# A change to a kernel

A Trainium2 kernel in raw Bass. Each change is traced through the code before it is run; then its result is given, and at the end why.

## The inputs

From the reference program:

~~~python
kernel_name = 'mk_conv_preact_d4_conv_nhwc768_r4_ed9d26'
~~~

The reference program's inputs, by name, type and shape:

~~~text
x: float32 [2, 48, 48, 192]
L0_conv_registers: float32 [16, 192]
L0_conv_qkv_w: float32 [576, 192]
L0_conv_qkv_b: float32 [576]
L0_conv_out_w: float32 [192, 192]
L0_conv_out_b: float32 [192]
L1_conv_in_proj_w: float32 [192, 192]
L1_conv_conv_w: float32 [96, 1, 3, 3]
L1_conv_conv_b: float32 [96]
L1_conv_x_proj_w: float32 [4, 44, 96]
L1_conv_dt_projs_w: float32 [4, 96, 12]
L1_conv_dt_projs_b: float32 [4, 96]
L1_conv_A_logs: float32 [384, 16]
L1_conv_Ds: float32 [384]
L1_conv_out_norm_g: float32 [96]
L1_conv_out_norm_b: float32 [96]
L1_conv_out_proj_w: float32 [192, 96]
L2_conv_in_proj_w: float32 [192, 192]
L2_conv_conv_w: float32 [96, 1, 3, 3]
L2_conv_conv_b: float32 [96]
L2_conv_x_proj_w: float32 [4, 44, 96]
L2_conv_dt_projs_w: float32 [4, 96, 12]
L2_conv_dt_projs_b: float32 [4, 96]
L2_conv_A_logs: float32 [384, 16]
L2_conv_Ds: float32 [384]
L2_conv_out_norm_g: float32 [96]
L2_conv_out_norm_b: float32 [96]
L2_conv_out_proj_w: float32 [192, 96]
L3_conv_qkv_w: float32 [192, 576]
L3_conv_qkv_b: float32 [576]
L3_conv_proj_w: float32 [192, 192]
L3_conv_proj_b: float32 [192]
L3_conv_rel_pos_h: float32 [31, 16]
L3_conv_rel_pos_w: float32 [31, 16]
~~~

## The kernel

This version passes the check below. Parts that the changes do not touch are left out, as marked.

~~~python
from contextlib import ExitStack
import numpy as np
import concourse.bass as bass
from concourse import mybir
F32 = mybir.dt.float32
F16 = mybir.dt.float16
BF16 = mybir.dt.bfloat16
ALU = mybir.AluOpType
ACT = mybir.ActivationFunctionType
AX_X = mybir.AxisListType.X
B, H, W, C = 2, 48, 48, 192
L = H * W
TOK = B * L
CP, CC = 96, 2
# ... lines 15 to 19 left out
CH = 512
LCH = [(s, min(CH, L - s)) for s in range(0, L, CH)]
# ... lines 22 to 31 left out
DI, NS, DT_R, ND = 96, 16, 12, 4
# ... lines 33 to 40 left out
A_MOST, DT_LEAST = 2.0 ** 115, 2.0 ** -109
class Chain:
    def __init__(self, eng, sem, base=0):
        self.eng, self.sem, self.base, self.n = eng, sem, base, 0
    def __call__(self, ins):
        self.n += 1
        ins.then_inc(self.sem, 1)
        self.eng.wait_ge(self.sem, self.base + self.n)
class Scope:
    def __init__(self, nc, name):
        self.nc, self.name, self.stack, self.sems = nc, name, ExitStack(), []
# ... lines 52 to 58 left out
    def sb(self, name, shape, dtype=F32):
        return self.stack.enter_context(self.nc.sbuf_tensor(f"{self.name}_{name}", shape, dtype))
    def ps(self, name, shape, dtype=F32):
        return self.stack.enter_context(self.nc.psum_tensor(f"{self.name}_{name}", shape, dtype))
    def sem(self, name):
        self.sems.append(self.nc.alloc_semaphore(f"{self.name}_{name}"))
        return self.sems[-1]
    def block(self):
        return self.nc.Block()
def group_norm(nc, name, X, XN, group_mean, load=None):
# ... lines 69 to 79 left out
        loaded = s.sem("loaded")
# ... lines 81 to 84 left out
        parts = [(c, b) for c in range(CC) for b in range(B)]
# ... lines 86 to 88 left out
                def _(sp):
                    load(sp, loaded)
# ... lines 91 to 123 left out
            def _(pe):
                pe.wait_ge(channel_ready, 1)
                pe.matmul(gm_ps[:, 0:CC * B], group_mean[:, :], mv[:, :, 0], start=True, stop=True)\
                  .then_inc(gm_ready, 1)
                pe.wait_ge(spread_ready, 1)
                pe.matmul(gv_ps[:, 0:CC * B], group_mean[:, :], spread[:], start=True, stop=True)\
                  .then_inc(gv_ready, 1)
            @block.scalar
            def _(act):
                act.wait_ge(var_ready, 1)
                act.activation(sd[:], sd[:], ACT.Sqrt).then_inc(sd_ready, 1)
                act.wait_ge(affine_ready, 1)
                for n, (c, b) in enumerate(parts):
                    if n % 2 == 0:
                        act.activation(XN[:, c, b * L:(b + 1) * L], X[:, c, b * L:(b + 1) * L],
                                       ACT.Identity, scale=rstd[:, n:n + 1], bias=shift[:, n:n + 1])\
                           .then_inc(xn_act, 1)
                act.wait_ge(xn_act, 2)
# ... lines 142 to 146 left out
        loaded, ready, added, stored = (s.sem(n) for n in ("loaded", "ready", "added", "stored"))
# ... lines 148 to 179 left out
            def _(dve):
                for n, (m, at, w) in enumerate(jobs):
                    dve.wait_ge(ready, n + 1)
                    x = X[:, m, at:at + w]
                    if bias_dram is not None:
                        dve.scalar_tensor_tensor(x, acc[n % 4][:, 0:w], b_sb[:, m:m + 1], x,
                                                 ALU.add, ALU.add).then_inc(added, 1)
                    else:
                        dve.tensor_tensor(x, acc[n % 4][:, 0:w], x, ALU.add).then_inc(added, 1)
                dve.wait_ge(added, len(jobs))
def qk_projection(nc, name, XN, wT, bias_dram, homes, regs=None, q_keep=None, early=(),
                  patches=False, copies=2):
# ... lines 192 to 198 left out
        hi = s.sb("hi", [CP, 2, LK], F16)
        lo = s.sb("lo", [CP, 2, LK], F16)
        acc = [s.ps(f"acc{i}", [CP, CH]) for i in range(4)]
        loaded, ready, valued, rounded, split = (
            s.sem(n) for n in ("loaded", "ready", "valued", "rounded", "split"))
        stored = [s.sem(f"stored{i}") for i in range(2)]
# ... lines 205 to 275 left out
            def _(act):
                for n, (slot, q, c, b, at, w, _) in enumerate(jobs):
                    act.wait_ge(valued, n + 1)
                    if slot >= 2:
                        act.wait_ge(stored[slot % 2], 16 * copies * (slot // 2))
                    act.activation(stored_order(n, hi[:, slot % 2, at:at + w]), home(n, value(n)), ACT.Copy)\
                       .then_inc(rounded, 1)
def v_projection(nc, name, XN, wT, bias_dram, V, regs=None):
    with Scope(nc, name) as s:
        w_sb = s.sb("w", [CP, CC, C])
        bias = s.sb("bias", [128, C])
        r_sb = s.sb("r", [CP, CC, NREG])
        acc = [s.ps(f"acc{i}", [128, CH]) for i in range(4)]
        loaded, ready, done = s.sem("loaded"), s.sem("ready"), s.sem("done")
# ... lines 290 to 293 left out
            def _(sp):
                sp.dma_start(w_sb[:], wT.rearrange("(k p) n -> p k n", p=CP)[:, :, 2 * C:3 * C]).then_inc(loaded, 16)
                sp.dma_start(bias[:], bias_dram[2 * C:3 * C].rearrange("(a n) -> a n", a=1).to_broadcast([128, C]))\
                  .then_inc(loaded, 16)
                if regs is not None:
                    sp.dma_start(r_sb[:], regs.rearrange("(k p) n -> p k n", p=CP)).then_inc(loaded, 16)
                sp.wait_ge(loaded, n_loads)
            @block.tensor
            def _(pe):
                pe.wait_ge(loaded, n_loads)
                for n, (tile, rows) in enumerate(jobs):
                    if n >= 4:
                        pe.wait_ge(done, n - 3)
                    for k in range(CC):
                        src = XN[:, k, tile * 128:(tile + 1) * 128] if rows == 128 else r_sb[:, k, :]
                        mm = pe.matmul(acc[n % 4][0:rows, 0:C], src, w_sb[:, k, :], start=k == 0, stop=k == CC - 1)
                    mm.then_inc(ready, 1)
            @block.vector
            def _(dve):
                dve.wait_ge(loaded, n_loads)
                for n, (tile, rows) in enumerate(jobs):
                    dve.wait_ge(ready, n + 1)
                    dve.tensor_tensor(V[0:rows, tile, :, 0:HD], acc[n % 4][0:rows, 0:C].rearrange("p (h d) -> p h d", d=HD),
                                      bias[0:rows, :].rearrange("p (h d) -> p h d", d=HD), ALU.add)\
                       .then_inc(done, 1)
                dve.wait_ge(done, len(jobs))
# ... lines 320 to 327 left out
def layer0_attention(nc, parts_dram, V, mask_d, eye_bf_d, eye, o_dram, sum_dram):
    HPB = 4
    UP = NPT
    U = 2 * UP
# ... lines 332 to 337 left out
    LEAD = U
    JB = NH // HPB
    LOADS, STORES = 6 * 16, 8 * 16
    with Scope(nc, "l0a") as s:
# ... lines 342 to 353 left out
        consts, ones_set, cleared = s.sem("consts"), s.sem("ones_set"), s.sem("cleared")
        loaded = [s.sem(f"loaded{i}") for i in range(HPB)]
        v_ready = [s.sem(f"v_ready{i}") for i in range(HPB)]
        stored = [s.sem(f"stored{i}") for i in range(2)]
        scored, maxed, exped, evac_dve, evac_act, summed, o_taken = (
            s.sem(n) for n in ("scored", "maxed", "exped", "evac_dve", "evac_act", "summed", "o_taken"))
        turned = [s.sem(f"turned{x}") for x in range(2)]
        def lead(eng, *sems):
            for x in sems:
                eng.sem_inc(x, LEAD)
        def unit(u):
            pair, v = divmod(u, UP)
            return 2 * pair + v % 2, 2 * (v // 2)
# ... lines 367 to 369 left out
        with s.block() as block:
# ... lines 371 to 493 left out
            def _(act):
                lead(act, exped, evac_act)
                def exps(i, u):
# ... lines 497 to 499 left out
                    for x in range(2):
                        last = act.activation(P[:, u % 2, x, :], s_ps[u % 2][:, x, 0:WKR], ACT.Exp,
                                              bias=nmax[:, u % 2, x:x + 1])
                    last.then_inc(exped, 1)
                def take(i, u):
                    act.wait_ge(turned[1], i * U + u + 1 + LEAD)
                    act.wait_ge(summed, i * NQ + u // 2 - 1 + LEAD)
                    evacuate(lambda o, p: act.activation(o, p, ACT.Copy), u, 1).then_inc(evac_act, 1)
                with act.Fori(0, B * JB) as i:
                    for u in range(U + 1):
                        if u < U:
# ... lines 511 to 517 stand in the diff
    with Scope(nc, name) as s:
        w_sb = s.sb("w", [CP, CC, 2 * DI])
# ... lines 520 to 524 left out
        conv = s.sb("conv", [DI, B, L])
        e = s.sb("e", [DI, B, L])
        x_ps = [s.ps(f"x{i}", [DI, CH]) for i in range(3)]
        z_ps = [s.ps(f"zp{i}", [DI, CH]) for i in range(3)]
        c_ps = [s.ps(f"c{i}", [DI, CH]) for i in range(2)]
        loaded, padded, x_ready, placed, z_ready, z_moved, diag_made, taps_summed = (
# ... lines 531 to 536 stand in the diff
        strips = [(b, r) for b in range(B) for r in range(0, H, PH)]
# ... lines 538 to 540 left out
        UNIT = 2 * PH
# ... lines 542 to 544 left out
        with s.block() as block:
            @block.sync
            def _(sp):
                sp.dma_start(w_sb[:], t[pre + "in_wT"].rearrange("(k p) n -> p k n", p=CP)).then_inc(loaded, 16)
                sp.dma_start(cw[:], t[pre + "conv_w"]).then_inc(loaded, 16)
                sp.dma_start(cb[:], t[pre + "conv_b"]).then_inc(loaded, 16)
                for n, (b, r) in enumerate(strips):
# ... lines 552 to 559 stand in the diff
                def project(n, half, out, done):
                    b, r = strips[n]
                    at = b * L + r * W
                    for k in range(CC):
                        mm = pe.matmul(out[:, 0:STRIP], w_sb[:, k, half * DI:(half + 1) * DI],
                                       XN[:, k, at:at + STRIP], start=k == 0, stop=k == CC - 1)
                    mm.then_inc(done, 1)
# ... lines 567 to 571 left out
                for j, (b, r) in enumerate(PE_STRIPS):
# ... lines 573 to 579 left out
                    for k in range(9):
                        mm = pe.matmul(c_ps[j % 2][:, 0:STRIP].rearrange("p (h w) -> p h w", w=W), diag[:, k, :],
# ... lines 582 to 585 left out
            def _(pool):
                pool.memset(pad[:], 0.0).then_inc(padded, 1)
# ... lines 588 to 621 left out
            def _(dve):
# ... lines 623 to 627 left out
                for b, r in DVE_UNITS:
                    dve.wait_ge(placed, placed_for(b, r + UNIT))
                    c = image_of(conv[:, b, :])[:, r:r + UNIT, :]
                    for k in range(9):
                        src = pad[:, b, r + k // 3:r + k // 3 + UNIT, k % 3:k % 3 + W]
                        if k == 0:
                            link(dve.tensor_scalar(c, src, cw[:, 0:1], cb[:, 0:1], ALU.mult, ALU.add))
                        else:
                            link(dve.scalar_tensor_tensor(c, src, cw[:, k:k + 1], c, ALU.mult, ALU.add))
                    dve.sem_inc(tapped, 1)
                for b in range(B):
                    dve.wait_ge(exped, b + 1)
                    dve.tensor_scalar(e[:, b, :], e[:, b, :], 1.0, E_MOST, ALU.add, ALU.min).then_inc(raised, 1)
                for b in range(B):
# ... lines 642 to 850 stand in the diff
    TC = 768
# ... lines 852 to 860 left out
    with Scope(nc, name) as s:
        PICK = s.sb("pick", [DI, NG, 128], BF16)
        SUM = s.sb("sum", [128, NG, 32])
        EYE = s.sb("eye", [DI, DI])
        A = s.sb("a", [128, ND * NN])
# ... lines 866 to 872 left out
        S = s.sb("s", [128, NN, TC])
# ... lines 874 to 879 left out
        consts = s.sem("consts")
        loaded = [s.sem(f"loaded{i}") for i in range(2)]
        rep_loaded = [s.sem(f"rep_loaded{i}") for i in range(2)]
        a_capped, a_exped, a_turned = s.sem("a_capped"), s.sem("a_exped"), s.sem("a_turned")
        du_made, dt_made, exped, multiplied, du_copied, pool_multiplied = (
            s.sem(n) for n in ("du_made", "dt_made", "exped", "multiplied", "du_copied", "pool_multiplied"))
# ... lines 886 to 905 left out
        with s.block() as block:
# ... lines 907 to 1058 left out
            def _(pool):
# ... lines 1060 to 1069 left out
                for st in range(STEPS):
                    k, p, d, c, n = place(st)
                    pool.wait_ge(scanned, st + 1)
                    if st >= NSC:
                        pool.wait_ge(piece_summed, ((st - NSC) // NT + 1) * NT)
# ... lines 1075 to 1095 stand in the diff
        z_loaded = [s.sem(f"z_loaded{b}") for b in range(B)]
        consts, centre_made = s.sem("consts"), s.sem("centre_made")
        centred, kept, squared, varied, logged, rooted, scaled, done = (
            s.sem(n) for n in ("centred", "kept", "squared", "varied", "logged", "rooted", "scaled", "done"))
# ... lines 1100 to 1104 left out
        def piece(buf, n):
            b, at = jobs[n]
            return buf[:, b, at:at + STRIP]
        with s.block() as block:
            @block.sync
# ... lines 1110 to 1123 stand in the diff
                        pe.wait_ge(logged, n - 3)
                    pe.matmul(var_ps[n % 4][:, 0:STRIP], ones_mean[:], piece(y, n), start=True, stop=True)\
                      .then_inc(varied, 1)
                for n in range(NJ + LAG):
                    if n < NJ:
# ... lines 1129 to 1131 left out
                        if n >= 4:
                            pe.wait_ge(kept, n - 3)
# ... lines 1134 to 1140 stand in the diff
                        take_variance(n - LAG)
            @block.scalar
            def _(act):
                for b in range(B):
                    act.wait_ge(z_loaded[b], 16)
                    act.activation(e[:, b, :], z[:, b, :], ACT.Exp, scale=-1.0).then_inc(zexped, 1)
# ... lines 1147 to 1153 stand in the diff
                        act.activation(piece(y, n), piece(yc, n), ACT.Square).then_inc(squared, 1)
                    if n >= LAG:
                        act.wait_ge(varied, n - LAG + 1)
                        act.activation(piece(y, n - LAG), var_ps[(n - LAG) % 4][:, 0:STRIP], ACT.Ln, bias=eps[:, 0:1])\
                           .then_inc(logged, 1)
                for b in range(B):
                    act.wait_ge(zlogged, b + 1)
                    act.activation(e[:, b, :], e[:, b, :], ACT.Exp, scale=-1.0).then_inc(zsigmoid, 1)
                for n in range(NJ):
                    act.wait_ge(logged, n + 1)
                    act.activation(piece(y, n), piece(y, n), ACT.Exp, scale=-0.5).then_inc(rooted, 1)
            @block.vector
            def _(dve):
                def finish(n):
                    b, at = jobs[n]
                    dve.wait_ge(scaled, n + 1)
                    dve.wait_ge(zgated, b + 1)
                    dve.scalar_tensor_tensor(YG[:, 0, b * L + at:b * L + at + STRIP], piece(yc, n), bb[:, 0:1], piece(z, n),
# ... lines 1172 to 1178 stand in the diff
                for n in range(NJ):
                    dve.wait_ge(centred, n + 1)
                    dve.tensor_copy(piece(yc, n), acc[n % 4][:, 0:STRIP]).then_inc(kept, 1)
# ... lines 1182 to 1196 left out
    LEAD = 16
# ... lines 1198 to 1200 left out
        hi = [s.sb(f"hi{i}", [CP, B, L], F16) for i in range(2)]
        lo = [s.sb(f"lo{i}", [CP, B, L], F16) for i in range(2)]
        acc = [s.ps(f"acc{i}", [CP, CH]) for i in range(4)]
        loaded, relative, cleared, ready, rounded, split = (
            s.sem(n) for n in ("loaded", "relative", "cleared", "ready", "rounded", "split"))
        stored = [s.sem(f"stored{i}") for i in range(2)]
        rows = [(grp, kind) for grp in range(2) for kind in range(2)]
        NR = len(rows)
        STORES = 16 * 2 * B
# ... lines 1210 to 1212 left out
        def lead(eng, *sems):
            for x in sems:
                eng.sem_inc(x, LEAD)
# ... lines 1216 to 1248 left out
            def _(pool):
                for x in (hi, lo):
                    for b in range(B):
                        pool.memset(image(x[0], b)[:, RW:H, :], 0.0).then_inc(cleared, 1)
                        pool.memset(image(x[1], b)[:, :, RW:W], 0.0).then_inc(cleared, 1)
# ... lines 1254 to 1282 left out
            def _(dve):
                lead(dve, split)
                dve.wait_ge(loaded, 32)
                dve.tensor_tensor(table[:], table[:], last[:], ALU.subtract).then_inc(relative, 1)
                dve.wait_ge(cleared, 4 * B)
                for c in range(CC):
                    for n, (r, g) in enumerate(jobs):
                        dve.wait_ge(rounded, c * J + n + 1 + LEAD)
                        dve.tensor_tensor(home(n, lo), banked(n), home(n, hi), ALU.subtract).then_inc(split, 1)
def layer3_attention(nc, t, qx_dram, kx_dram, hx_dram, V, eye, o_dram, sum_dram, inv_dram):
    LEAD = 160
# ... lines 1294 to 1296 left out
    NQC = len(LCH)
# ... lines 1298 to 1302 left out
    VAR = RK // 8
# ... lines 1304 to 1309 left out
    NP = 5
    LOADS, SHIFTS, STORES = 16 * (2 * VAR + 1), 16 * VAR, 16 * NQC
    with Scope(nc, "l3a") as s:
        Q = [s.sb(f"q{i}", [KROWS, VAR, L], F16) for i in range(HPB)]
        K = [s.sb(f"k{i}", [KROWS, L], F16) for i in range(HPB)]
        VH = [s.sb(f"vh{i}", [128, KT, ONE]) for i in range(HPB)]
# ... lines 1316 to 1329 left out
        consts, cleared = s.sem("consts"), s.sem("cleared")
        loaded = [s.sem(f"loaded{i}") for i in range(HPB)]
# ... lines 1332 to 1336 left out
        scored, exped, summed, o_taken, mx_made, mx_taken, m_made = (
            s.sem(n) for n in ("scored", "exped", "summed", "o_taken", "mx_made", "mx_taken", "m_made"))
# ... lines 1339 to 1364 left out
        for pos, what in enumerate(ring):
# ... lines 1366 to 1380 left out
        def lead(eng, *sems):
            for x in sems:
                eng.sem_inc(x, START.get(x, LEAD))
# ... lines 1384 to 1628 left out
        loaded = [s.sem(f"loaded{i}") for i in range(len(rows))]
# ... lines 1630 to 1662 left out
def build(nc, t, out):
    with ExitStack() as outer:
        g = Scope(nc, "g")
        outer.enter_context(g)
        X = g.sb("x", [CP, CC, TOK])
        group_mean = g.sb("group_mean", [CP, CP])
        eye = g.sb("eye", [128, 128])
        ones_mean = g.sb("ones_mean", [DI, DI])
        def dram(name, shape, dtype):
            return nc.dram_tensor(name, shape, dtype, kind="Internal").ap()
# ... lines 1673 to 1678 left out
            sp.dma_start(eye[:], t["eye"]).then_inc(sem, 16)
            sp.dma_start(ones_mean[:], t["ones_mean"]).then_inc(sem, 16)
        load.total = 16 * (CC * B + 3)
        with Scope(nc, "l0") as s0:
# ... lines 1683 to 1729 left out
                def _(sp):
                    sp.wait_ge(v_loaded, 16 * B * NPT * (len(CUTS) + 1))
            layer0_attention(nc, parts, V, t["l0_mask"], t["eye_bf"], eye, o_dram, sum_dram)
# ... lines 1733 to 1736 left out
            out_projection(nc, "l0p", X, OT, t["l0_owT"], t["L0_conv_out_b"], CP, CC)
# ... lines 1738 to 1744 stand in the diff
            y_dram = dram(pre + "y", [B * 2 + 1, DI, L], F32)
            with Scope(nc, pre + "u") as su:
                U = su.sb("u", [DI, B, L])
                UT = su.sb("ut", [DI, B, L])
# ... lines 1749 to 1760 stand in the diff
        hx_dram = dram("l3_hx", [BH, RK, 2, L], F16)
        ox_dram = dram("l3_out", [BH + 1, HD, L], F32)
        sum_dram = dram("l3_sums", [BH + 1, L], F32)
        inv_dram = dram("l3_inverses", [BH + 1, L], F32)
# ... lines 1765 to 1768 left out
        with Scope(nc, "l3") as s3:
            V = s3.sb("v", [128, TOK // 128, NH, HD])
            with Scope(nc, "l3q") as sq:
                QF = sq.sb("qf", [CP, CC, TOK])
                with Scope(nc, "l3n") as sn:
                    XN = sn.sb("xn", [CP, CC, TOK])
# ... lines 1775 to 1796 left out
    key, row, col = np.arange(L), np.arange(L) // W, np.arange(L) % W
# ... lines 1798 to 1823 left out
def kernel(**inputs):
# ... lines 1825 to 1827 left out
    turned = lambda m: np.ascontiguousarray(m.T)
    data = {
# ... lines 1830 to 1838 left out
    for kind, n in enumerate(("rel_pos_h", "rel_pos_w")):
        for head in range(HPC):
            at = slice(head * HD, (head + 1) * HD)
            rel[0, at, kind, head // 3, TAB - RW:, head % 3] = w[n][RW - 1::-1].T
            rel[1, at, kind, head // 3, TAB - RW:, head % 3] = w[n][RW:].T
    data["l3_rel"] = rel
    for layer in (1, 2):
        w = {n[8:]: v for n, v in a.items() if n.startswith(f"L{layer}_conv_")}
        p = f"l{layer}_"
# ... lines 1848 to 1858 stand in the diff
        al = w["A_logs"].reshape(2, 2, 3, 4, 8, NS).transpose(4, 5, 1, 0, 3, 2)
        data[p + "A"] = np.ascontiguousarray(al.reshape(128, 48))
        data[p + "norm_g"] = w["out_norm_g"].reshape(DI, 1)
        data[p + "norm_b"] = w["out_norm_b"].reshape(DI, 1)
        data[p + "owT"] = turned(w["out_proj_w"])
# ... lines 1864 to 1870 left out
~~~

## The check

Each version is built for the chip and then run in the instruction-level simulator with its race detector on. The run must end, and the outputs must be finite and agree with the reference within bounds. A version can fail by a data race, a semaphore race, a deadlock, NaN or inf, wrong values, a read of memory that it has not written, or a refusal by the build. The simulator fills memory that was never written with NaN and refuses most reads of bytes that still belong to an earlier tile. The race detector takes semaphore waits and drains, with what follows from them, as order. Queue order serves between TensorE's matmuls and transposes, except in the row-tile case below; on another engine it does not order a compute instruction's write after an earlier compute instruction's read, whatever the distance. It also counts as data races, when nothing orders them, two engines on one PSUM bank and 32-partition quadrant, reads included; two matmuls from different row tiles of one tiling mode into one bank and quadrant; and two Pool instructions in which different Q7 cores both read or both write the same 16 partitions, the cores being counted from each operand's start partition. A wait on an engine's compute instruction covers its earlier compute instructions. Most reads of SBUF or PSUM bytes last written under another tensor's name are refused, padding included.

## Change 1, to the kernel above

~~~diff
--- before.py
+++ after.py
@@ -511,7 +511,7 @@
                             exps(i, u)
                         if u >= 1:
                             take(i, u - 1)
-def ssm_conv(nc, name, XN, t, pre, U, UT, z_dram, eye):
+def ssm_conv(nc, name, XN, t, pre, U, UT, z_dram, u_dram, eye):
     PADW = W + 2
     STRIP = PH * W
     E_MOST = 3e38
@@ -531,6 +531,7 @@
             s.sem(n) for n in ("loaded", "padded", "x_ready", "placed", "z_ready", "z_moved", "diag_made",
                                "taps_summed"))
         z_stored = [s.sem(f"z_stored{i}") for i in range(2)]
+        u_stored = s.sem("u_stored")
         tapped, own, strip_moved, exped, raised, logged, sigmoid, gated, turned = (
             s.sem(n) for n in ("tapped", "own", "strip_moved", "exped", "raised", "logged", "sigmoid", "gated",
                                "turned"))
@@ -552,8 +553,12 @@
                     sp.wait_ge(z_moved, n + 1)
                     at = b * L + r * W
                     sp.dma_start(z_dram[:, at:at + STRIP], z[:, n % 2, :]).then_inc(z_stored[n % 2], 16)
+                for b in range(B):
+                    sp.wait_ge(gated, b + 1)
+                    sp.dma_start(u_dram[b], U[:, b, :]).then_inc(u_stored, 16)
                 for x in z_stored:
                     sp.wait_ge(x, 16 * n_s // 2)
+                sp.wait_ge(u_stored, 16 * B)
             @block.tensor
             def _(pe):
                 pe.wait_ge(loaded, 48)
@@ -642,209 +647,193 @@
                     dve.wait_ge(sigmoid, b + 1)
                     dve.tensor_tensor(U[:, b, :], conv[:, b, :], e[:, b, :], ALU.mult).then_inc(gated, 1)
                 dve.wait_ge(gated, B)
-def ssm_prepare(nc, name, t, pre, U, UT, dt_dram, du_dram, bc_dram, skip_dram):
-    LEAD = 4
+def ssm_prepare(nc, name, t, pre, U, UT, dt_dram, du_dram, bc_dram):
+    UNITS = B * ND
+    WIDE = [(at, min(2 * CH, L - at)) for at in range(0, L, 2 * CH)]
+    NW = len(WIDE)
+    NP = 4
     with Scope(nc, name) as s:
-        wx = s.sb("wx", [DI, ND, CP])
+        wx = s.sb("wx", [DI, ND, 2 * NS])
+        wxdt = s.sb("wxdt", [DT_R, ND, DI])
         wdt = s.sb("wdt", [DT_R, ND, DI])
-        bdt = s.sb("bdt", [DI, ND])
-        Dk = s.sb("dk", [DI, ND])
-        dsum = s.sb("dsum", [DI, 1])
-        skip = s.sb("skip", [DI, L])
-        XD = s.sb("xd", [CP, 2, L])
-        T = s.sb("t", [DI, 2, L])
-        E = s.sb("e", [DI, 2, L])
-        Wb = s.sb("wb", [DI, 2, L])
-        parts = {k: s.sb(f"parts_{k}", [DI, 3, L], BF16) for k in ("t", "u")}
-        xd_ps = [s.ps(f"xd{i}", [CP, CH]) for i in range(4)]
-        dt_ps = [s.ps(f"dt{i}", [DI, CH]) for i in range(4)]
-        loaded = s.sem("loaded")
-        xd_made, xd_taken, dt_made, dt_taken = (s.sem(n) for n in ("xd_made", "xd_taken", "dt_made", "dt_taken"))
-        absed, exped, plus1, delta, logged, softed, dt_done, du_done, dt_held = (
-            s.sem(n) for n in ("absed", "exped", "plus1", "delta", "logged", "softed", "dt_done", "du_done",
-                               "dt_held"))
-        hi = {k: s.sem(f"hi_{k}") for k in parts}
-        rest = {k: s.sem(f"rest_{k}") for k in parts}
-        mid = {k: s.sem(f"mid_{k}") for k in parts}
-        low = {k: s.sem(f"low_{k}") for k in parts}
-        stored = {k: s.sem(f"stored_{k}") for k in ("x0", "x1", *parts)}
-        skipped, skip_stored, skip_own = s.sem("skipped"), s.sem("skip_stored"), s.sem("skip_own")
-        STORES = {"x0": 2 * 16, "x1": 2 * 16, "t": 16, "u": 16}
-        ROUNDS = {"x0": B * ND // 2, "x1": B * ND // 2, "t": B * ND, "u": B * ND}
-        def lead(eng, *sems):
-            for x in sems:
-                eng.sem_inc(x, LEAD)
-        def whole(k, n):
-            return {"t": T, "u": E}[k][:, n % 2, :]
-        SPLITS = ("u", "t")
-        PRODUCTS = [("xd", c) for c in range(4)] + [("dt", 0), ("xd", 4)] + [("dt", c) for c in range(1, 5)]
-        def source(k, b):
-            return (UT if k % 2 else U)[:, bass.ds(b, 1), :]
+        bias = s.sb("bias", [128, ND])
+        weights = s.sb("weights", [DI, ND, 128])
+        T = s.sb("t", [128, 3, L])
+        E = s.sb("e", [DI, 3, L])
+        Wb = s.sb("wb", [DI, L])
+        LN = s.sb("ln", [DI, L])
+        high = {w: s.sb(f"high_{w}", [DI, 2, L], BF16) for w in "tu"}
+        middle = {w: s.sb(f"middle_{w}", [DI, 2, L], BF16) for w in "tu"}
+        low = {w: s.sb(f"low_{w}", [DI, L], BF16) for w in "tu"}
+        x_ps = [s.ps(f"x{i}", [128, 2, CH]) for i in range(NP)]
+        loaded, folded, placed, made, taken = (
+            s.sem(n) for n in ("loaded", "folded", "placed", "made", "taken"))
+        absed, exped, raised, logged, joined, turned = (
+            s.sem(n) for n in ("absed", "exped", "raised", "logged", "joined", "turned"))
+        dt_done, du_done = s.sem("dt_done"), s.sem("du_done")
+        done = {"t": dt_done, "u": du_done}
+        highed, rested, middled, lowed = (
+            {w: s.sem(f"{n}_{w}") for w in "tu"} for n in ("highed", "rested", "middled", "lowed"))
+        bc_stored = [s.sem(f"bc_stored{i}") for i in range(3)]
+        high_stored = [s.sem(f"high_stored{i}") for i in range(2)]
+        middle_stored = [s.sem(f"middle_stored{i}") for i in range(2)]
+        low_stored = s.sem("low_stored")
+        def unit(n):
+            b, r = divmod(n, ND)
+            return b, (0, 2, 1, 3)[r]
+        def source(n):
+            b, k = unit(n)
+            return (UT if k % 2 else U)[:, b, :]
+        def whole(w, n):
+            return {"t": T, "u": E}[w][0:DI, n % 3, :]
         with s.block() as block:
             @block.sync
             def _(sp):
-                sp.dma_start(wx[:], t[pre + "xwT"].rearrange("k p n -> p k n")).then_inc(loaded, 16)
+                sp.dma_start(wx[:], t[pre + "xw_bc"].rearrange("k p n -> p k n")).then_inc(loaded, 16)
+                sp.dma_start(wxdt[:], t[pre + "xw_dt"].rearrange("k p n -> p k n")).then_inc(loaded, 16)
                 sp.dma_start(wdt[:], t[pre + "dtwT"].rearrange("k p n -> p k n")).then_inc(loaded, 16)
-                sp.dma_start(bdt[:], t[pre + "dtb"]).then_inc(loaded, 16)
-                sp.dma_start(Dk[:], t[pre + "D"]).then_inc(loaded, 16)
-                with sp.Fori(0, B) as b:
-                    sp.wait_ge(skipped, b + 1 + LEAD)
-                    sp.dma_start(skip_dram[bass.ds(b, 1), :, :].rearrange("a p l -> (a p) l"), skip[:])\
-                      .then_inc(skip_stored, 16)
-                    for k in range(ND):
-                        n = b * ND + k
-                        at = b * ND + (k % 2) * 2 + k // 2
-                        sp.wait_ge(xd_taken, (n + 1) * len(LCH) + LEAD)
-                        for j, row in enumerate((32, 64)):
-                            sp.dma_start(bc_dram[bass.ds(at * 2 + j, 1), :, :].rearrange("a n l -> (a n) l"),
-                                         XD[row:row + NS, k % 2, :]).then_inc(stored[f"x{k % 2}"], 16)
-                        for w, d in (("u", du_dram), ("t", dt_dram)):
-                            sp.wait_ge(low[w], n + 1 + LEAD)
-                            sp.dma_start(d[bass.ds(at, 1), :, :, :].rearrange("a c p l -> (a p) c l"), parts[w][:])\
-                              .then_inc(stored[w], 16)
-                for w in stored:
-                    sp.wait_ge(stored[w], STORES[w] * ROUNDS[w] + 1)
-                sp.wait_ge(skip_stored, 16 * B + 1)
+                sp.dma_start(bias[0:DI, :], t[pre + "dtb"]).then_inc(loaded, 16)
+                homes = {"t": dt_dram, "u": du_dram}
+                for n in range(UNITS + 2):
+                    if n < UNITS:
+                        sp.wait_ge(taken, (n + 1) * NW)
+                        sp.dma_start(bc_dram[2 * n:2 * n + 2, :, :].rearrange("a n l -> (a n) l"), T[DI:128, n % 3, :])\
+                          .then_inc(bc_stored[n % 3], 16)
+                        for w in "tu":
+                            sp.wait_ge(highed[w], n + 1)
+                            sp.dma_start(homes[w][n, 0, :, :], high[w][:, n % 2, :]).then_inc(high_stored[n % 2], 16)
+                    if 1 <= n <= UNITS:
+                        for w in "tu":
+                            sp.wait_ge(middled[w], n)
+                            sp.dma_start(homes[w][n - 1, 1, :, :], middle[w][:, (n - 1) % 2, :])\
+                              .then_inc(middle_stored[(n - 1) % 2], 16)
+                    if n >= 2:
+                        for w in "tu":
+                            sp.wait_ge(lowed[w], n - 1)
+                            sp.dma_start(homes[w][n - 2, 2, :, :], low[w][:]).then_inc(low_stored, 16)
+                for i, x in enumerate(bc_stored):
+                    sp.wait_ge(x, 16 * len(range(i, UNITS, 3)))
+                for x in (*high_stored, *middle_stored):
+                    sp.wait_ge(x, 32 * UNITS // 2)
+                sp.wait_ge(low_stored, 32 * UNITS)
             @block.tensor
             def _(pe):
                 pe.wait_ge(loaded, 64)
-                lead(pe, xd_made, dt_made)
-                with pe.Fori(0, B) as b:
-                    for k in range(ND):
-                        n = b * ND + k
-                        for what, c in PRODUCTS:
-                            m = n * len(LCH) + c
-                            bank = (k * len(LCH) + c) % 4
-                            at, w = LCH[c]
-                            if what == "xd":
-                                pe.wait_ge(xd_taken, m + LEAD - 3)
-                                pe.matmul(xd_ps[bank][:, 0:w], wx[:, k, :], source(k, b)[:, :, at:at + w],
-                                          start=True, stop=True).then_inc(xd_made, 1)
-                            else:
-                                pe.wait_ge(xd_taken, m + 1 + LEAD)
-                                pe.wait_ge(dt_taken, m + LEAD - 3)
-                                pe.matmul(dt_ps[bank][:, 0:w], wdt[:, k, :], XD[0:DT_R, k % 2, at:at + w],
-                                          start=True, stop=True).then_inc(dt_made, 1)
+                for k in range(ND):
+                    mm = pe.matmul(x_ps[0][0:DI, 0, k * DI:(k + 1) * DI], wxdt[:, k, :], wdt[:, k, :],
+                                   start=True, stop=True)
+                mm.then_inc(folded, 1)
+                pe.wait_ge(placed, 3)
+                for n in range(UNITS):
+                    _, k = unit(n)
+                    for j, (at, w) in enumerate(WIDE):
+                        m = n * NW + j
+                        if m >= NP:
+                            pe.wait_ge(taken, m - NP + 1)
+                        for y in range(0, w, CH):
+                            mm = pe.matmul(x_ps[m % NP][:, y // CH, 0:min(CH, w - y)], weights[:, k, :],
+                                           source(n)[:, at + y:at + min(y + CH, w)], start=True, stop=True)
+                        mm.then_inc(made, 1)
             @block.scalar
             def _(act):
-                act.wait_ge(loaded, 64)
-                lead(act, xd_taken, dt_taken, absed, exped, logged, *hi.values(), *mid.values())
-                for x in stored.values():
-                    act.sem_inc(x, 1)
-                def project(b, k):
-                    n = b * ND + k
-                    act.wait_ge(stored[f"x{k % 2}"], b * (ND // 2 * 32) + k // 2 * 32 + 1)
-                    for c in range(len(LCH) + 1):
-                        m = n * len(LCH) + c
-                        if c < len(LCH):
-                            at, w = LCH[c]
-                            act.wait_ge(xd_made, m + 1 + LEAD)
-                            act.activation(XD[:, k % 2, at:at + w], xd_ps[(k * len(LCH) + c) % 4][:, 0:w], ACT.Copy)\
-                               .then_inc(xd_taken, 1)
-                        if c >= 1:
-                            at, w = LCH[c - 1]
-                            if c == 1:
-                                act.wait_ge(low["t"], n + LEAD - 1)
-                            act.wait_ge(dt_made, m + LEAD)
-                            act.activation(T[:, k % 2, at:at + w], dt_ps[(k * len(LCH) + c - 1) % 4][:, 0:w], ACT.Identity,
-                                           bias=bdt[:, k:k + 1]).then_inc(dt_taken, 1)
-                def soften(b, k):
-                    n = b * ND + k
-                    act.wait_ge(low["u"], n + LEAD - 1)
-                    act.wait_ge(dt_taken, (n + 1) * len(LCH) + LEAD)
-                    act.activation(E[:, k % 2, :], T[:, k % 2, :], ACT.Abs).then_inc(absed, 1)
-                    act.wait_ge(absed, n + 1 + LEAD)
-                    act.activation(E[:, k % 2, :], E[:, k % 2, :], ACT.Exp, scale=-1.0).then_inc(exped, 1)
-                def take_log(b, k):
-                    n = b * ND + k
-                    act.wait_ge(delta, n + 1 + LEAD)
-                    act.activation(Wb[:, k % 2, :], Wb[:, k % 2, :], ACT.Ln).then_inc(logged, 1)
-                def high_parts(b, k):
-                    n = b * ND + k
-                    for w, done in (("u", du_done), ("t", dt_held)):
-                        act.wait_ge(done, n + 1 + LEAD)
-                        act.wait_ge(stored[w], n * STORES[w] + 1)
-                        act.activation(parts[w][:, 0, :], whole(w, k), ACT.Copy).then_inc(hi[w], 1)
-                def middle_parts(b, k):
-                    n = b * ND + k
-                    for w in SPLITS:
-                        act.wait_ge(rest[w], n + 1 + LEAD)
-                        act.activation(parts[w][:, 1, :], whole(w, k), ACT.Copy).then_inc(mid[w], 1)
-                with act.Fori(0, B) as b:
-                    for k in range(ND + 1):
-                        if k < ND:
-                            project(b, k)
-                            soften(b, k)
-                        if k >= 1:
-                            high_parts(b, k - 1)
-                        if k < ND:
-                            take_log(b, k)
-                        if k >= 1:
-                            middle_parts(b, k - 1)
+                act.wait_ge(folded, 1)
+                act.activation(weights[:, :, 0:DI], x_ps[0][0:DI, 0, 0:ND * DI].rearrange("p (k n) -> p k n", n=DI),
+                               ACT.Copy).then_inc(placed, 1)
+                act.wait_ge(placed, 3)
+                def project(n):
+                    _, k = unit(n)
+                    if n >= 3:
+                        act.wait_ge(bc_stored[n % 3], 16 * (n // 3))
+                        act.wait_ge(lowed["t"], n - 2)
+                        act.wait_ge(lowed["u"], n - 2)
+                    for j, (at, w) in enumerate(WIDE):
+                        m = n * NW + j
+                        act.wait_ge(made, m + 1)
+                        out = T[:, n % 3, at:at + w]
+                        src = x_ps[m % NP][:, 0, 0:w] if w <= CH else x_ps[m % NP][:]
+                        if w > CH:
+                            out = out.rearrange("p (y w) -> p y w", w=CH)
+                        act.activation(out, src, ACT.Identity, bias=bias[:, k:k + 1]).then_inc(taken, 1)
+                def exponential(n):
+                    act.wait_ge(taken, (n + 1) * NW)
+                    act.activation(E[:, n % 3, :], T[0:DI, n % 3, :], ACT.Abs).then_inc(absed, 1)
+                    act.wait_ge(absed, n + 1)
+                    act.activation(E[:, n % 3, :], E[:, n % 3, :], ACT.Exp, scale=-1.0).then_inc(exped, 1)
+                def logarithm(n):
+                    act.wait_ge(raised, n + 1)
+                    if n >= 1:
+                        act.wait_ge(dt_done, n)
+                    act.activation(LN[:], Wb[:], ACT.Ln).then_inc(logged, 1)
+                def high_parts(n):
+                    for i, w in enumerate("tu"):
+                        act.wait_ge(done[w], n + 1)
+                        if n >= 2:
+                            act.wait_ge(high_stored[n % 2], 32 * (n // 2))
+                            act.wait_ge(rested[w], n - 1)
+                        act.activation(high[w][:, n % 2, :], whole(w, n), ACT.Copy).then_inc(highed[w], 1)
+                def middle_parts(n):
+                    for w in "tu":
+                        act.wait_ge(rested[w], n + 1)
+                        if n >= 2:
+                            act.wait_ge(middle_stored[n % 2], 32 * (n // 2))
+                            act.wait_ge(lowed[w], n - 1)
+                        act.activation(middle[w][:, n % 2, :], whole(w, n), ACT.Copy).then_inc(middled[w], 1)
+                project(0)
+                exponential(0)
+                logarithm(0)
+                for n in range(UNITS + 1):
+                    if n + 1 < UNITS:
+                        project(n + 1)
+                        exponential(n + 1)
+                    if n < UNITS:
+                        high_parts(n)
+                    if n >= 1:
+                        middle_parts(n - 1)
+                    if n + 1 < UNITS:
+                        logarithm(n + 1)
             @block.vector
             def _(dve):
+                dve.memset(bias[DI:128, :], 0.0).then_inc(placed, 1)
                 dve.wait_ge(loaded, 64)
-                lead(dve, plus1, delta, dt_done, skipped, du_done, dt_held, *low.values())
-                dve.sem_inc(skip_stored, 1)
-                skip_link = Chain(dve, skip_own)
-                skip_link(dve.tensor_reduce(dsum[:], Dk[:], AX_X, ALU.add))
-                def soften(b, k):
-                    n = b * ND + k
-                    if k == 0:
-                        dve.wait_ge(skip_stored, b * 16 + 1)
-                        dve.tensor_scalar(skip[:], U[:, bass.ds(b, 1), :], dsum[:, 0:1], None, ALU.mult)\
-                           .then_inc(skipped, 1)
-                    dve.wait_ge(exped, n + 1 + LEAD)
-                    dve.tensor_scalar(Wb[:, k % 2, :], E[:, k % 2, :], 1.0, None, ALU.add).then_inc(plus1, 1)
-                    dve.wait_ge(plus1, n + 1 + LEAD)
-                    dve.scalar_tensor_tensor(E[:, k % 2, :], Wb[:, k % 2, :], 1.0, E[:, k % 2, :],
-                                             ALU.subtract, ALU.subtract).then_inc(delta, 1)
-                def finish(b, k):
-                    n = b * ND + k
-                    dve.wait_ge(softed, n + 1 + LEAD)
-                    dve.scalar_tensor_tensor(T[:, k % 2, :], T[:, k % 2, :], 0.0, Wb[:, k % 2, :],
-                                             ALU.max, ALU.add).then_inc(dt_done, 1)
-                    dve.wait_ge(dt_done, n + 1 + LEAD)
-                    dve.tensor_tensor(E[:, k % 2, :], T[:, k % 2, :],
-                                      source(k, b).rearrange("p a l -> p (a l)"), ALU.mult)\
-                       .then_inc(du_done, 1)
-                    dve.wait_ge(du_done, n + 1 + LEAD)
-                    dve.tensor_scalar(T[:, k % 2, :], T[:, k % 2, :], DT_LEAST, None, ALU.max)\
-                       .then_inc(dt_held, 1)
-                def low_parts(b, k):
-                    n = b * ND + k
-                    for w in SPLITS:
-                        dve.wait_ge(mid[w], n + 1 + LEAD)
-                        dve.tensor_tensor(parts[w][:, 2, :], whole(w, k), parts[w][:, 1, :], ALU.subtract)\
-                           .then_inc(low[w], 1)
-                with dve.Fori(0, B) as b:
-                    for k in range(ND + 1):
-                        if k < ND:
-                            soften(b, k)
-                        if k >= 1:
-                            low_parts(b, k - 1)
-                        if k < ND:
-                            finish(b, k)
-            @block.gpsimd
-            def _(pool):
-                lead(pool, softed, *rest.values())
-                def soften(b, k):
-                    n = b * ND + k
-                    pool.wait_ge(logged, n + 1 + LEAD)
-                    pool.tensor_tensor(Wb[:, k % 2, :], Wb[:, k % 2, :], E[:, k % 2, :], ALU.subtract)\
-                        .then_inc(softed, 1)
-                def rests(b, k, which):
-                    n = b * ND + k
-                    for w in which:
-                        pool.wait_ge(hi[w], n + 1 + LEAD)
-                        pool.tensor_tensor(whole(w, k), whole(w, k), parts[w][:, 0, :], ALU.subtract)\
-                            .then_inc(rest[w], 1)
-                with pool.Fori(0, B) as b:
-                    for k in range(ND + 1):
-                        if k >= 1:
-                            rests(b, k - 1, SPLITS)
-                        if k < ND:
-                            soften(b, k)
+                dve.tensor_copy(weights[:, :, DI:128], wx[:]).then_inc(placed, 1)
+                def soften(n):
+                    x, e = T[0:DI, n % 3, :], E[:, n % 3, :]
+                    dve.wait_ge(exped, n + 1)
+                    if n >= 1:
+                        dve.wait_ge(logged, n)
+                        dve.wait_ge(turned, n)
+                    dve.tensor_scalar(Wb[:], e, 1.0, None, ALU.add).then_inc(raised, 1)
+                    dve.scalar_tensor_tensor(x, x, DT_LEAST, e, ALU.max, ALU.add).then_inc(joined, 1)
+                    dve.wait_ge(raised, n + 1)
+                    dve.wait_ge(joined, n + 1)
+                    dve.scalar_tensor_tensor(x, Wb[:], 1.0, x, ALU.subtract, ALU.subtract).then_inc(turned, 1)
+                def finish(n):
+                    x = T[0:DI, n % 3, :]
+                    dve.wait_ge(logged, n + 1)
+                    dve.wait_ge(turned, n + 1)
+                    dve.tensor_tensor(x, LN[:], x, ALU.subtract).then_inc(dt_done, 1)
+                    dve.wait_ge(dt_done, n + 1)
+                    dve.tensor_tensor(E[:, n % 3, :], x, source(n), ALU.mult).then_inc(du_done, 1)
+                def rests(n):
+                    for w in "tu":
+                        dve.wait_ge(highed[w], n + 1)
+                        dve.tensor_tensor(whole(w, n), whole(w, n), high[w][:, n % 2, :], ALU.subtract).then_inc(rested[w], 1)
+                def low_parts(n):
+                    for w in "tu":
+                        dve.wait_ge(middled[w], n + 1)
+                        if n >= 1:
+                            dve.wait_ge(low_stored, 32 * n)
+                        dve.tensor_tensor(low[w][:], whole(w, n), middle[w][:, n % 2, :], ALU.subtract).then_inc(lowed[w], 1)
+                soften(0)
+                for n in range(UNITS + 2):
+                    if n < UNITS:
+                        finish(n)
+                    if 1 <= n <= UNITS:
+                        rests(n - 1)
+                    if n >= 2:
+                        low_parts(n - 2)
+                    if n + 1 < UNITS:
+                        soften(n + 1)
 def ssm_scan(nc, name, t, pre, dt_dram, du_dram, bc_dram, y_dram):
     NG, NT = 4, 3
     NN = NG * NT
@@ -1075,21 +1064,24 @@
                     pool.tensor_tensor(SC[:, st % NSC, :], S[:, n, :], REPC[k % 2][:], ALU.mult).then_inc(weighted, 1)
                     if st % NT == 0 and st + NT + GP < STEPS:
                         weigh_inputs(st + NT + GP)
-def ssm_gate(nc, name, t, pre, eye, ones_mean, y_dram, skip_dram, z_dram, YG):
+def ssm_gate(nc, name, t, pre, eye, ones_mean, y_dram, u_dram, z_dram, YG):
     STRIP = PH * W
     E_MOST = 3e38
     LAG = 2
     with Scope(nc, name) as s:
         y = s.sb("y", [DI, B, L])
         yt = s.sb("yt", [DI, B, L])
-        sk = s.sb("sk", [DI, B, L])
+        u = s.sb("u", [DI, B, L])
         z = s.sb("z", [DI, B, L])
         e = s.sb("e", [DI, B, L])
         yc = s.sb("yc", [DI, B, L])
         g = s.sb("g", [DI, 1])
         bb = s.sb("b", [DI, 1])
         eps = s.sb("eps", [DI, 1])
+        Dk = s.sb("dk", [DI, ND])
+        dsum = s.sb("dsum", [DI, 1])
         centre = s.sb("centre", [DI, DI])
+        centre_skip = s.sb("centre_skip", [DI, DI])
         acc = [s.ps(f"acc{i}", [DI, CH]) for i in range(4)]
         var_ps = [s.ps(f"var{i}", [DI, CH]) for i in range(4)]
         loaded = [s.sem(f"loaded{b}") for b in range(B)]
@@ -1110,14 +1102,15 @@
             def _(sp):
                 sp.dma_start(g[:], t[pre + "norm_g"]).then_inc(consts, 16)
                 sp.dma_start(bb[:], t[pre + "norm_b"]).then_inc(consts, 16)
+                sp.dma_start(Dk[:], t[pre + "D"]).then_inc(consts, 16)
                 for b in range(B):
                     sp.dma_start(z[:, b, :], z_dram[:, b * L:(b + 1) * L]).then_inc(z_loaded[b], 16)
                 for b in range(B):
-                    for dst, src in ((y, y_dram[2 * b + 1]), (yt, y_dram[2 * b + 2]), (sk, skip_dram[b])):
+                    for dst, src in ((y, y_dram[2 * b + 1]), (yt, y_dram[2 * b + 2]), (u, u_dram[b])):
                         sp.dma_start(dst[:, b, :], src).then_inc(loaded[b], 16)
             @block.tensor
             def _(pe):
-                pe.wait_ge(centre_made, 2)
+                pe.wait_ge(centre_made, 4)
                 def take_variance(n):
                     pe.wait_ge(squared, n + 1)
                     if n >= 4:
@@ -1134,7 +1127,7 @@
                         turned = yt[:, b, :].rearrange("p (w h) -> p h w", h=H)[:, at // W:at // W + PH, :]
                         out = acc[n % 4][:, 0:STRIP]
                         pe.matmul(out, centre[:], piece(y, n), start=True, stop=False)
-                        pe.matmul(out, centre[:], piece(sk, n), start=False, stop=False)
+                        pe.matmul(out, centre_skip[:], piece(u, n), start=False, stop=False)
                         pe.matmul(out.rearrange("p (h w) -> p h w", w=W), centre[:], turned, start=False, stop=True)\
                           .then_inc(centred, 1)
                     if n >= LAG:
@@ -1147,7 +1140,7 @@
                 for b in range(B):
                     act.wait_ge(zraised, b + 1)
                     act.activation(e[:, b, :], e[:, b, :], ACT.Ln).then_inc(zlogged, 1)
-                act.wait_ge(centre_made, 2)
+                act.wait_ge(centre_made, 4)
                 for n in range(NJ + LAG):
                     if n < NJ:
                         act.wait_ge(kept, n + 1)
@@ -1172,7 +1165,10 @@
                                              ALU.add, ALU.mult).then_inc(done, 1)
                 dve.memset(eps[:], 1e-5).then_inc(centre_made, 1)
                 dve.tensor_tensor(centre[:], eye[0:DI, 0:DI], ones_mean[:], ALU.subtract).then_inc(centre_made, 1)
-                dve.wait_ge(consts, 32)
+                dve.wait_ge(consts, 48)
+                dve.tensor_reduce(dsum[:], Dk[:], AX_X, ALU.add).then_inc(centre_made, 1)
+                dve.wait_ge(centre_made, 3)
+                dve.tensor_scalar(centre_skip[:], centre[:], dsum[:, 0:1], None, ALU.mult).then_inc(centre_made, 1)
                 for b in range(B):
                     dve.wait_ge(zexped, b + 1)
                     dve.tensor_scalar(e[:, b, :], e[:, b, :], 1.0, E_MOST, ALU.add, ALU.min).then_inc(zraised, 1)
@@ -1738,7 +1734,7 @@
         for layer in (1, 2):
             pre = f"l{layer}_"
             z_dram = dram(pre + "z", [DI, TOK], F32)
-            skip_dram = dram(pre + "skip", [B, DI, L], F32)
+            u_dram = dram(pre + "u", [B, DI, L], F32)
             dt_dram = dram(pre + "dtp", [B * ND, 3, DI, L], BF16)
             du_dram = dram(pre + "dup", [B * ND, 3, DI, L], BF16)
             bc_dram = dram(pre + "bcp", [B * ND * 2, NS, L], F32)
@@ -1749,12 +1745,12 @@
                 with Scope(nc, pre + "n") as sn:
                     XN = sn.sb("xn", [CP, CC, TOK])
                     group_norm(nc, f"gn{layer}", X, XN, group_mean)
-                    ssm_conv(nc, pre + "conv", XN, t, pre, U, UT, z_dram, eye)
-                ssm_prepare(nc, pre + "prep", t, pre, U, UT, dt_dram, du_dram, bc_dram, skip_dram)
+                    ssm_conv(nc, pre + "conv", XN, t, pre, U, UT, z_dram, u_dram, eye)
+                ssm_prepare(nc, pre + "prep", t, pre, U, UT, dt_dram, du_dram, bc_dram)
             ssm_scan(nc, pre + "scan", t, pre, dt_dram, du_dram, bc_dram, y_dram)
             with Scope(nc, pre + "o") as so:
                 YG = so.sb("yg", [DI, 1, TOK])
-                ssm_gate(nc, pre + "gate", t, pre, eye, ones_mean, y_dram, skip_dram, z_dram, YG)
+                ssm_gate(nc, pre + "gate", t, pre, eye, ones_mean, y_dram, u_dram, z_dram, YG)
                 out_projection(nc, pre + "proj", X, YG, t[pre + "owT"], None, DI, 1)
         qx_dram = dram("l3_qx", [BH, QROWS, L], F16)
         kx_dram = dram("l3_kx", [BH, 3 * HD, L], F16)
@@ -1848,11 +1844,8 @@
         data[p + "in_wT"] = turned(w["in_proj_w"])
         data[p + "conv_w"] = w["conv_w"].reshape(DI, 9)
         data[p + "conv_b"] = w["conv_b"].reshape(DI, 1)
-        xw = np.zeros((ND, DI, CP), np.float32)
-        xw[:, :, 0:DT_R] = w["x_proj_w"][:, 0:DT_R].transpose(0, 2, 1)
-        xw[:, :, 32:32 + NS] = w["x_proj_w"][:, DT_R:DT_R + NS].transpose(0, 2, 1)
-        xw[:, :, 64:64 + NS] = w["x_proj_w"][:, DT_R + NS:].transpose(0, 2, 1)
-        data[p + "xwT"] = xw
+        data[p + "xw_bc"] = np.ascontiguousarray(w["x_proj_w"][:, DT_R:].transpose(0, 2, 1))
+        data[p + "xw_dt"] = np.ascontiguousarray(w["x_proj_w"][:, 0:DT_R])
         data[p + "dtwT"] = np.ascontiguousarray(w["dt_projs_w"].transpose(0, 2, 1))
         data[p + "dtb"] = turned(w["dt_projs_b"])
         data[p + "D"] = turned(w["Ds"].reshape(ND, DI))
~~~

### Trace

1. Hunks in order.
 - `ssm_conv`: new `u_dram` argument, semaphore `u_stored`, and two stores of `U[:, b, :]`.
 - `ssm_prepare`: rewritten. Folded weights `weights`, three slots in `T` and `E`, single `Wb`, `LN` and `low`, two slots in `high` and `middle`, four two-bank `x_ps`, new semaphores, Pool block removed, skip product removed.
 - `ssm_gate`: `sk` becomes `u`; new `Dk`, `dsum`, `centre_skip`; `centre_made` goes 2 to 4, `consts` 32 to 48.
 - `build`: `skip_dram` becomes `u_dram`.
 - `kernel`: `xwT` becomes `xw_bc` and `xw_dt`.

2. `ssm_conv` store. The store of `U[:, b, :]` follows `sp.wait_ge(gated, b + 1)`. `gated` rises once per b, with the product into `U[:, b, :]`. SP ends on `u_stored >= 32`, the full count of two DMAs, so the bytes are in DRAM before the gate loads `u_dram[b]`.

3. Folding. `pe.matmul(x_ps[0][0:DI, 0, k*DI:...], wxdt[:, k, :], wdt[:, k, :])` has K=12, M=96, N=96, giving [input, output] per k. The four outputs fill columns 0..383 of one bank. Each has `start=True`, but per the Trainium skill's PSUM page `first_mm` clears the bits and not the data, and the columns are disjoint. The values survive until ACT copies them after `folded >= 1`. `placed` reaches 3 from one ACT and two DVE increments, and every wait on it asks for all 3. DVE's copy follows `loaded >= 64`, so `bias` is loaded for ACT too. The memset covers bias rows 96..127 and the DMA rows 0..95.

4. Main products. L=2304, so WIDE is 1024, 1024, 256 and NW=3. Four `x_ps` of 4 KiB fill exactly 8 banks. At m=4 PE waits `taken >= 1`; at m=23, `taken >= 20`, which is job 19 in the same buffer. Each matmul stays within one bank, N at most 512. ACT reads [128,2,512] into a matching view of `T`; the last piece is 256 wide and flat. Shapes agree.

5. Layout. `unit(n)` gives k = 0,2,1,3. The old slot was `(k % 2) * 2 + k // 2`, so k=2 had slot 1 and k=1 slot 2; the same. Rows 96..127 of `T` are 16 B rows and 16 C rows, going to `bc_dram[2n]` and `[2n+1]`, as before.

6. Space, per partition. `T`+`E` 55,296; `Wb`+`LN` 18,432; `high`+`middle` 36,864; `low` 9,216; `U`+`UT` 36,864; `X` 36,864; small ones about 7,000. The sum is about 200,500, against about 212,800. It fits.

7. Values. `joined` makes x = max(x, least) + e; `turned` makes (Wb - 1) - x; `finish` makes ln(Wb) - x. That equals ln(1+e) + max(x, least) + (e - (Wb - 1)), softplus with its rounding correction. A lower bound near `DT_LEAST` remains, since the e term or the constant is kept.

8. Slot reuse across engines. `project(3)` waits `bc_stored[0] >= 16`, `lowed["t"] >= 1` and `lowed["u"] >= 1`: unit 0 is finished in `T` and `E`. `project(7)` waits `bc_stored[1] >= 32` and `lowed >= 5`, unit 4. `high_parts(2)` waits `high_stored[0] >= 32` and `rested >= 1`. `middle_parts(2)` waits `middle_stored[0] >= 32` and `lowed >= 1`. `low_parts(n)` waits `low_stored >= 32 * n`. Two DMAs share each count, but every wait asks for the full total of what had been issued, and the second wait of a pair repeats one already met. `Wb` is guarded by `logged >= n` and `turned >= n`, `LN` by `dt_done >= n`.

9. DVE against itself in `T`. `finish(n)` ends with `dve.tensor_tensor(E[:, n % 3, :], x, source(n), ALU.mult).then_inc(du_done, 1)`, which reads `T[0:DI, n % 3]`. Later `rests(n)` begins with w="t" and overwrites that same region in place. What orders this write after the read? Its own wait is `highed["t"] >= n + 1`. ACT raises that after `done["t"]`, which is `dt_done >= n + 1`, and `dt_done` belongs to the instruction before the multiply. So `highed["t"]` does not cover the multiply. Only `highed["u"]` comes after `du_done`, and it is waited for after the T write.

10. Trip n=0 of step 9. DVE runs `finish(0)`, `soften(1)`, `finish(1)`, `rests(0)`. `soften(1)` has `dve.wait_ge(raised, 2)` on a DVE instruction issued after the multiply, and that wait covers earlier ones. Trip n=6 is the same through `soften(7)`, `raised >= 8`. These are ordered.

11. Last trip, n=7 (UNITS=8). At loop index 7 DVE runs `finish(7)`, `rests(6)`, `low_parts(5)`; `if n + 1 < UNITS` drops `soften(8)`. At index 8 it runs `rests(7)`. The waits in between are `highed >= 7`, `middled >= 6` and `low_stored >= 160`. ACT had issued `high_parts(6)` and `middle_parts(5)` before `logarithm(7)`, whose `logged >= 8` DVE awaited before `finish(7)`; none depends on the multiply. `low_stored >= 160` is unit 4's lows, made at DVE index 6. Then `highed["t"] >= 8`: ACT's `high_parts(7)` awaits for "t" `dt_done >= 8`, `high_stored[1] >= 96` (units 1, 3, 5) and `rested["t"] >= 6` (`rests(5)`, index 6). All come before the multiply. `middle_parts(6)`, which waits for `rested >= 7`, is issued after `high_parts(7)`.

12. Thus the read of `T[0:DI, 1, :]` by the unit 7 multiply and the write by `rests(7)` "t" have no semaphore between them. The intervening four DVE instructions do not help, because queue order on this engine does not order a write after an earlier read at any distance. The removed block had `dve.wait_ge(du_done, n + 1 + LEAD)` before its next write to `T`; that wait is gone.

13. Other same-engine pairs. `turned` writes x after `raised` and `joined`; the multiply writes `E` after those too; `rests(7)` "u" follows `highed["u"] >= 8` and so `du_done >= 8`. These are closed.

14. Gate. `dsum` follows `consts >= 48`; `centre_skip` follows `centre_made >= 3`, which are eps, centre and dsum, all on DVE. PE waits for 4. `centre_skip` with `u` yields centre times the summed D times u, the old skip term. `u` is covered by the same `loaded[b]` as `sk` was.

15. Forecast. Build, space, counts and values appear sound, and no cycle of waits shows. The one fault is the unordered write after read on `T` slot 1 at the last unit of `ssm_prepare`, present on every schedule because no wait chain contains it. A data race is the expected first report.

Verdict before the run: it fails with a data race (chance of passing: 9 in 100).

### Result

The version passed the check. It also gave the right result on a Trainium2 chip.

## Why change 1 passed

A near version failed with a data race:

~~~text
PsumBankConflict: PSUM bank conflict (core 0): Activation READ(l1_prep_x0) and the earlier PE WRITE(l1_prep_x0) both use PSUM bank 0, partitions 0-31, and nothing orders them: the earlier instruction is PE instruction #4203 and engine Activation is only synchronized with PE instructions through #4202.
Prior Instruction I-4402 :  PE Matmult wait:S[l1_prep_placed]>=2 out=[dt.float32@l1_prep_x0_set:[[1024, 128], [1, 512]]] in=[dt.float32@l1_u_u_set:[[4608, 96], [1, 512]], dt.float32@l1_prep_weights_set:[[512, 96], [1, 128]]] start_tensor_calc=True stop_tensor_calc=True tile_size=(128, 128) tile_position=(0, 0) 
[cut]
~~~

From that version to this one:

~~~diff
--- before.py
+++ after.py
@@ -724,5 +724,5 @@
                                    start=True, stop=True)
                 mm.then_inc(folded, 1)
-                pe.wait_ge(placed, 2)
+                pe.wait_ge(placed, 3)
                 for n in range(UNITS):
                     _, k = unit(n)
~~~

The riskiest reuse is `x_ps[0]`. It first holds the four folded products that ACT copies into `weights`, then the output of main job m=0, a PE write. Jobs 0 to 3 wait on no `taken`, so only `pe.wait_ge(placed, 3)` stands between ACT's read and PE's overwrite.

`placed` gets one increment from ACT's copy and two from DVE, the bias memset and the copy into `weights[:, :, DI:128]`. Three requires ACT's, whatever the order.

The near version waited for 2, which the two DVE increments can supply. Its message names ACT's READ and PE's WRITE of `l1_prep_x0`, bank 0, with the PE instruction waiting on `l1_prep_placed>=2`. "Only synchronized with PE instructions through #4202" is likely ACT's `folded` wait. By the code, PE could then also read `weights[:, :, 0:DI]` before ACT had written it (not run as a separate report).

The bank rule comes from the message and from the Trainium skill's PSUM page: engines must be kept apart per bank and quadrant, reads included. The need for the third increment comes from the code.

For the pair the trace blamed, no printed semaphore wait was found. The passes show that the detector did not report it and that one chip run was right. They do not show why.

The trace in hindsight. Step 15 and the verdict went wrong: a data race as the expected report, "present on every schedule". Step 12's finding stands as far as the print goes: recounting the waits from `finish(7)` to `rests(7)` confirms that none printed covers the multiply. Step 15 and the verdict turned that into a near-certain report, and the result refutes this. Which ordering or detector behaviour accepts the pair is not settled by anything printed.

Step 12 never weighed the datapath. `rests(7)` comes on the same engine after four intervening instructions. The Trainium skill's TensorE page calls this queue strict FIFO, and its VectorE page says that an unheld next operation can start early. The latter's measured same-engine failures are reads after writes, not writes after reads. That was visible beforehand and argued against harm on the chip, though it does not supply an ordering under the check's stated rule.

Step 3 did reach the line the near run tests ("every wait on it asks for all 3"), but never named the overwrite of `x_ps[0]` that it prevents. The slot counts, the space sum and the softplus algebra recount correctly. Whatever step 12 describes, the passing version contains it.

To carry over. When a PSUM buffer first serves a setup product and then the main loop, and a wait is to order the overwrite, check that the wait needs the reading engine's own increment, directly or through other engines' waits for it, not just a count that other engines can supply without it.
